# A change to a kernel

A Trainium2 kernel in raw Bass. Each change is traced through the code before it is run; then its result is given, and at the end why.

## The inputs

From the reference program:

~~~python
kernel_name = 'mk_vit_tower_d1_tok_img768_r4_17024e'
~~~

The reference program's inputs, by name, type and shape:

~~~text
x: float32 [16, 3, 96, 96]
L0_tok_ln_weight: float32 [3840]
L0_tok_ln_bias: float32 [3840]
L0_tok_proj_weight: float32 [192, 3840]
L0_tok_proj_bias: float32 [192]
L0_attn_w_qkv: float32 [192, 2304]
L0_attn_scale: float32 [12]
L0_attn_w_out: float32 [768, 192]
L0_attn_b_out: float32 [192]
L0_ffn_Ws: float32 [192, 9]
L0_ffn_bs: float32 [9]
L0_ffn_W1: float32 [9, 192, 768]
L0_ffn_b1: float32 [9, 768]
L0_ffn_W2: float32 [9, 768, 192]
L0_ffn_b2: float32 [9, 192]
~~~

## The kernel

This version passes the check below. Parts that the changes do not touch are left out, as marked.

~~~python
import numpy as np
import concourse.bass as bass
from concourse import mybir
from contextlib import ExitStack
B, C, IMG, PATCH, SIDE = 16, 3, 96, 16, 6
N = SIDE * SIDE
TOK = B * N
D = 192
DH = D // 2
XL = 8
PIX = C * PATCH * 2
HALO = 4 * C * PATCH // XL
ROWS = PIX + HALO
SHIFTS = 5
PATCH_DIM = PATCH * PATCH * C * SHIFTS
HEADS, HD = 12, 64
INNER = HEADS * HD
HP = HEADS // 2
KEEP = int(N * 0.75)
assert N - 1 - KEEP == 8
PAIRS = B // 2
PT = 2 * N
EXP, FF = 9, 768
FM = FF // 128
P = 128
TT = (TOK + P - 1) // P
GS = 64
GROUPS = (TOK + (EXP - 1) * (GS - 1)) // GS
TILES = (GROUPS + 1) // 2
SLOTS = TILES * P
STEPS = (TOK + GS - 1) // GS
ROW = D + 2
BIG = 1e30
EPS = 1e-5
POOL_SLOTS = 6
PROJ_BANK = (4, 5, 6, 1, 4)
HN_BANK = (7, 0, 7, 5, 6)
XN_BANK = (2, 3, 2, 3, 6)
def hidden_bank(s):
    return 2 if s < TILES - 1 else 0
def rows(t):
    return min(P, TOK - t * P)
CONST = {}
# ... lines 44 to 48 left out
CONST_W = _at
def constants():
    t = np.zeros((P, CONST_W), np.float32)
    def col(n):
        return t[:, CONST[n][0]:CONST[n][1]]
# ... lines 54 to 61 left out
    col("steps")[:] = np.tile(np.arange(STEPS) * GS, 8)
# ... lines 63 to 73 left out
def build(nc, xk, pk, ph, lnw, lnb, pb, wqkv, scale, wout, bout, ws, bs, w1, b1, w2, b2, b1c, consts, out):
# ... lines 75 to 78 left out
    ALU = mybir.AluOpType
    ACT = mybir.ActivationFunctionType
    AX = mybir.AxisListType
    xg_dram = nc.dram_tensor("xg_scratch", (SLOTS + TT * P, ROW), fp32).ap()
    acc_dram = nc.dram_tensor("acc_scratch", (TOK + 1, D), fp32).ap()
    with ExitStack() as ctx:
        def sb(name, shape, dt=fp32):
            return ctx.enter_context(nc.sbuf_tensor(name, shape, dt))
        def sem(name):
            return ctx.enter_context(nc.semaphore(name))
        A_W = 2 * EXP * FF + EXP * FM * D
        with nc.sbuf_tensor("region_tokenizer", [P, A_W], fp32) as region:
            pass
        with nc.sbuf_tensor("wq_high", [P, 6 * INNER], fp22) as wq_high_all:
# ... lines 93 to 95 left out
        def take(width, shape, **kw):
            nonlocal at
            v = region[:, at:at + width].rearrange(shape, **kw)
            at += width
            return v
# ... lines 101 to 112 left out
        def const(n, p0=0, p1=P):
            return cst[p0:p1, CONST[n][0]:CONST[n][1]]
# ... lines 115 to 121 left out
        with nc.sbuf_tensor("wq_s", [P, 6 * INNER], fp32) as wq_all:
            pass
        with nc.sbuf_tensor("wq_low", [P, 6 * INNER], fp22) as wq_low_all:
            pass
        wb1_all = sb("second_up_w", [P, 4 * FF])
        common_low = sb("common_up_low", [P, 2 * FF], fp22)[0:DH, :].rearrange("p (k f) -> p k f", k=2)
        wq_s, wq_high, wq_low = (w[0:DH, :].rearrange("p (k n) -> p k n", k=2)
                                 for w in (wq_all, wq_high_all, wq_low_all))
        wo_s = sb("wo_s", [P, HP, D])
        ws_s = sb("ws_s", [DH, 2, EXP])
        b2_s = sb("b2_s", [EXP, D])
        b1_s = sb("b1_s", [P, FM])
# ... lines 134 to 144 left out
        with nc.sbuf_tensor("hnT_high", [DH, 2, TOK], fp22) as hnT_high:
            pass
        xnT = sb("xnT", [DH, 2, TOK])
        hnT_low = sb("hnT_low", [DH, 2, TOK], fp22)
        with nc.sbuf_tensor("qT", [P, HP, TOK], fp32) as qT:
            pass
        wb2_all = sb("second_down_w", [P, 2 * FM * D])
        xn_high = sb("xn_high", [DH, 2, TOK], fp22)
        xn_low = hnT_low
        kT = sb("kT", [P, HP, TOK])
        oT = kT
        hcT = oT[:, :, :]
        with nc.sbuf_tensor("before_common_high", [P, 5000], fp32) as _:
            with nc.sbuf_tensor("common_up_high", [P, 2 * FF], fp22) as common_high_all:
                pass
        common_high = common_high_all[0:DH, :].rearrange("p (k f) -> p k f", k=2)
        work = sb("work", [P, 6912])
        at = 0
        def take2(width, shape, **kw):
            nonlocal at
            v = work[:, at:at + width].rearrange(shape, **kw)
            at += width
            return v
# ... lines 168 to 227 left out
        ps = ctx.enter_context(nc.psum_tensor("ps", [P, 8, 512], fp32))
# ... lines 229 to 239 left out
        neg_scale, high_w, low_w, hT_low, last_probs = sem("neg_scale"), sem("high_weights"), sem("low_weights"), sem("hnT_low"), sem("last_probs")
        common_high_w, common_low_w, xn_high_ev, xn_low_done, w1b0_in, w20_in = (sem(n) for n in (
            "common_high_weights", "common_low_weights", "xn_high", "xn_low", "common_up_second_in", "common_down_in"))
        h_done, h_out_b, s_cleared = sem("h_done"), sem("h_with_b_out"), sem("dots_banks_cleared")
        ln_chain, ve_done, rl_done, hn_done, hT_mm, hT_ev = (sem(n) for n in (
            "ln_chain", "ln_var", "ln_rstd", "hn_done", "hnT_mm", "hnT_ev"))
        qk_mm, v_mm, s_mm, t_mm, av_mm = (sem(n) for n in (
# ... lines 247 to 261 left out
        xT_mm, xT_ev, f1_mm, f1_ev, f2T_mm, f2T_ev, f2_mm, y_ev = (sem(n) for n in (
            "xT_mm", "xT_ev", "up_mm", "gelu_done", "hT_mm", "hT_ev2", "down_mm", "y_ev"))
        meta_in, rows_ready, stored, rows_out = (sem(n) for n in (
            "meta_in", "row_numbers", "common_stored", "rows_out"))
# ... lines 266 to 268 left out
        def wait(eng, s, n):
            if not isinstance(n, int) or n > 0:
                eng.wait_ge(s, n)
        block = ctx.enter_context(nc.Block())
        @block.sync
        def _(sp):
            first = slice(*CONST["count"])
            sp.dma_start(cst[:, first], consts[:, first]).then_inc(count_in, 16)
            for i in range(4):
# ... lines 278 to 280 left out
            for f in range(SHIFTS):
                sp.dma_start(pw[0:PIX, f], pk[:, f]).then_inc(pw_in[f], 16)
                if f == 0:
                    sp.dma_start(pw[PIX:ROWS, 0], ph).then_inc(ph_in, 16)
            rest = slice(0, CONST["count"][0])
            sp.dma_start(cst[:, rest], consts[:, rest]).then_inc(cst_in, 16)
            sp.dma_start(rowv[0:1, 0:D], pb).then_inc(small_in, 16)
# ... lines 288 to 301 left out
            sp.wait_ge(proj_mm, TT)
            sp.dma_start(w1b[0:DH, 0], w1[DH:D, 0]).then_inc(w1b0_in, 16)
            sp.dma_start(w2s[:, 0], w2[:, 0]).then_inc(w20_in, 16)
            sp.dma_start(w1b[0:DH, 1:EXP], w1[DH:D, 1:EXP]).then_inc(w1_in, 16)
            sp.dma_start(w1b[DH:DH + 1, :], b1).then_inc(w1_in, 16)
            sp.dma_start(w2s[:, 1:EXP], w2[:, 1:EXP]).then_inc(w2_in, 16)
            sp.wait_ge(v_mm, PAIRS)
            sp.dma_start(w1a[0:DH, 0], w1[0:DH, 0]).then_inc(wc_in, 16)
            sp.dma_start(w1a[0:DH, 1:EXP], w1[0:DH, 1:EXP]).then_inc(w1_in, 16)
            sp.wait_ge(scattered, 16 * TT)
            def load_tile(s):
                wait(sp, xT_mm, s - 1)
                sp.dma_start(xg[s % 2][:, 0, :], xg_dram[s * P:(s + 1) * P, 0:D]).then_inc(xg_in[s % 2], 16)
# ... lines 315 to 318 left out
            for t in range(TT):
# ... lines 320 to 322 left out
                for to in (acc_dram, out):
                    sp.dma_start(to[t * P:t * P + rows(t), :], acc[0:rows(t), t, :]).then_inc(stored, 16)
            for s in range(4, TILES):
                load_tile(s)
            sp.wait_ge(rows_out, 16 * TILES)
        @block.tensor
        def _(pe):
# ... lines 330 to 358 left out
            def transposes(t, ready, bank):
                pe.wait_ge(hn_done, ready)
                for k in range(2):
                    mm = nc.tensor.transpose(ps[0:DH, bank, k * P:k * P + rows(t)],
                                             hn[0:rows(t), t, k * DH:(k + 1) * DH],
                                             const("ident", 0, rows(t))[:, 0:rows(t)])
                mm.then_inc(hT_mm, 1)
            for t in range(TT):
                if t == 4:
                    pe.wait_ge(h_done, 1)
                for s in range(XL):
                    if s == POOL_SLOTS:
                        pe.wait_ge(fold_pool, 2 * (SHIFTS - 1))
                    if s == XL - 3 and t >= 2:
# ... lines 373 to 376 left out
                        transposes(t - 2, t - 1, HN_BANK[t - 2])
                    mm = nc.tensor.matmul(ps[0:rows(t), PROJ_BANK[t], 0:D],
                                          xc[0:ROWS, s, t * P:t * P + rows(t)], weff[0:ROWS, s, :],
                                          start=(s == 0), stop=(s == XL - 1))
                mm.then_inc(proj_mm, 1)
                if t == 0:
# ... lines 383 to 388 left out
                    for u in range(TT):
                        mm = nc.tensor.matmul(ps[0:rows(u), 3, u:u + 1], sqsum[:, 0, u * P:u * P + rows(u)],
                                              thirty2[:, 0:1], start=True, stop=True)
                    mm.then_inc(var_mm, 1)
# ... lines 393 to 395 left out
            def qk(half_, m):
                for which in range(2):
                    n = (half_ * HP + m) * 2 + which
                    wait(pe, qk_ev, n - 3)
                    for i, (w, x, k) in enumerate(split_terms):
                        mm = nc.tensor.matmul(ps[:, (2, 3, 0, 1)[n % 4], 0:288],
                                              w[:, k, which * INNER + m * P:which * INNER + (m + 1) * P],
                                              x[:, k, half_ * 288:half_ * 288 + 288],
                                              start=(i == 0), stop=(i == len(split_terms) - 1))
                    mm.then_inc(qk_mm, 1)
            def probs_T(s):
                if s < PAIRS - 1:
                    pe.wait_ge(probs, 2 * s + 2)
                else:
                    pe.wait_ge(last_probs, 2)
                for c, bank in enumerate((0, 1, 7)):
                    for g in range(4):
                        mm = nc.tensor.transpose(ps[0:PT, bank, g * P:(g + 1) * P],
                                                 pblk[s % 2][:, 4 * c + g, :], const("ident"))
                    mm.then_inc(t_mm, 1)
            def av(s):
                pe.wait_ge(v_ev, s + 1)
                wait(pe, o_ev, s)
                pe.wait_ge(t_ev, 3 * s + 3)
                for m in range(HP):
                    for odd in range(2):
                        mm = nc.tensor.matmul(ps[64 * odd:64 * odd + 64, 6, m * PT:(m + 1) * PT],
                                              vv[s % 2][0:PT, 2 * m + odd, :], pT[0:PT, odd * HP + m, :, :],
                                              start=True, stop=True)
                mm.then_inc(av_mm, 1)
            def values(s):
                wait(pe, v_ev, s)
                for c in range(2):
                    for i, (w, x, k) in enumerate(split_terms):
                        mm = nc.tensor.matmul(ps[0:PT, 2 + c, 0:384], x[:, k, s * PT:(s + 1) * PT],
                                              w[:, k, 2 * INNER + c * 384:2 * INNER + (c + 1) * 384],
                                              start=(i == 0), stop=(i == len(split_terms) - 1))
                mm.then_inc(v_mm, 1)
# ... lines 434 to 446 left out
            pe.wait_ge(hT_low, 3)
            for m in range(HP):
                qk(0, m)
                if m < 2:
                    transposes(3 + m, 4 + m, HN_BANK[3 + m])
            pe.wait_ge(hT_low, 5)
            for m in range(HP):
                qk(1, m)
                if m in (0, 3):
                    pe.wait_ge(qk_ev, 2 * HP)
                    dots(m // 3)
            pe.wait_ge(qk_ev, 4 * HP - 2)
            pe.wait_ge(low_w, 2)
            values(0)
            pe.wait_ge(qk_ev, 4 * HP)
            dots(2)
            values(1)
            for s in range(3, PAIRS):
                dots(s)
                probs_T(s - 3)
                values(s - 1)
                av(s - 3)
            pe.wait_ge(wo_in, 16)
            def out_proj(t):
                pe.wait_ge(o_ev, min(PAIRS, (t * P + rows(t) + PT - 1) // PT))
                wait(pe, h2_done, t - 1)
                bank = 4 + t % 2
                for m in range(HP):
                    mm = nc.tensor.matmul(ps[0:rows(t), bank, 0:D], oT[:, m, t * P:t * P + rows(t)],
                                          wo_s[:, m, :], start=(m == 0), stop=(m == HP - 1))
                mm.then_inc(om_mm, 1)
            def router(t):
                pe.wait_ge(hT_ev, TT + t + 1)
                for k in range(2):
                    mm = nc.tensor.matmul(ps[0:rows(t), 7, t * EXP:(t + 1) * EXP],
                                          xnT[:, k, t * P:t * P + rows(t)], ws_s[:, k, :],
                                          start=(k == 0), stop=(k == 1))
                mm.then_inc(lg_mm, 1)
            pe.wait_ge(d_ev, PAIRS)
            out_proj(0)
            probs_T(PAIRS - 3)
            values(PAIRS - 1)
            av(PAIRS - 3)
            out_proj(1)
            probs_T(PAIRS - 2)
            out_proj(2)
            av(PAIRS - 2)
            probs_T(PAIRS - 1)
            pe.wait_ge(v_ev, PAIRS)
            transposes(0, TT + 1, XN_BANK[0])
            av(PAIRS - 1)
            transposes(1, TT + 2, XN_BANK[1])
            out_proj(3)
            out_proj(4)
            def common_up(m, half_):
                terms = [(w, x, k) for w, x in ((common_high, xn_high), (common_low, xn_high),
                                                (common_high, xn_low)) for k in range(2)]
                for i, (w, x, k) in enumerate(terms):
                    if i == 4:
                        pe.wait_ge(xn_low_done, (3, TT)[half_])
                    mm = nc.tensor.matmul(ps[:, m % 3 * 2 + half_, 0:288], w[:, k, m * P:(m + 1) * P],
                                          x[:, k, half_ * 288:half_ * 288 + 288],
                                          start=(i == 0), stop=(i == len(terms) - 1))
                mm.then_inc(c1_mm, 1)
            pe.wait_ge(hT_ev, TT + 1)
            pe.wait_ge(xn_low_done, 1)
            transposes(2, TT + 3, XN_BANK[2])
            for t in range(3):
                router(t)
            pe.wait_ge(common_low_w, 2)
            pe.wait_ge(xn_high_ev, 3)
            common_up(0, 0)
            pe.wait_ge(hT_ev, TT + 2)
            pe.wait_ge(xn_low_done, 2)
            transposes(3, TT + 4, XN_BANK[3])
            pe.wait_ge(xn_low_done, 3)
            common_up(1, 0)
            transposes(4, TT + 5, XN_BANK[4])
            router(3)
            router(4)
            pe.wait_ge(xn_high_ev, TT)
            for m in range(FM):
                if m == 1:
                    pe.wait_ge(xn_low_done, 4)
                if m == 2:
                    pe.wait_ge(h2_done, TT)
                if m >= 3:
                    pe.wait_ge(c1_ev, m - 2)
                if m >= 2:
                    common_up(m, 0)
                common_up(m, 1)
                if m == 2:
                    pe.wait_ge(pf_done, TT)
                    for to, table, rhs, first, last in (
                            (ps[:, 6, 0:TT * 8], const("upper"), oh[:, :, 1:EXP], True, False),
                            (ps[:, 6, 0:TT * 8], ones[:, :], pf[:, 0:TT, :], False, True),
                            (ps[:, 6, TT * 8:TT * 8 + 8], ones[:, :], pf[:, TT, :], True, True)):
                        mm = nc.tensor.matmul(to, table, rhs, start=first, stop=last)
                    mm.then_inc(rank_mm, 1)
            pe.wait_ge(cm_done, 2)
            pe.wait_ge(slots_done, 3)
            for t in range(TT):
                mm = nc.tensor.transpose(ps[0:EXP, (7 if t < 4 else 6), t % 4 * P:t % 4 * P + P], cmix[:, t, :], const("ident"))
            mm.then_inc(cT_mm, 1)
            def tile_T(s):
                par = s % 2
                pe.wait_ge(xg_in[par], 16 * (s // 2 + 1))
                wait(pe, xT_ev, s - 1)
                for k in range(2):
                    mm = nc.tensor.transpose(ps[0:DH, (4, 7)[par], k * P:(k + 1) * P],
                                             xg[par][:, 0, k * DH:(k + 1) * DH], const("ident"))
                mm.then_inc(xT_mm, 1)
            def up(s):
                par = s % 2
                e = pe.value_load(texi[0:1, 2 * s:2 * s + 1], min_val=1, max_val=EXP - 1)
                pe.wait_ge(xT_ev, s + 1)
                pe.wait_ge(wb1_ready, s + 1)
                wait(pe, f1_ev, s)
                for c in range(2):
                    cols = slice(c * 384, (c + 1) * 384)
                    for k, (n, w) in enumerate(((DH, w1a), (DH + 1, w1b))):
                        nc.tensor.matmul(ps[0:GS, c, 0:384], xT[par][0:n, k, 0:GS],
                                         w[0:n, bass.ds(e, 1), cols], start=(k == 0), stop=(k == 1))
                        mm = nc.tensor.matmul(ps[GS:P, c, 0:384], xT[par][0:n, k, GS:P],
                                              wb1[par][0:n, k, cols], start=(k == 0), stop=(k == 1))
                mm.then_inc(f1_mm, 1)
            def hidden_T(s):
                pe.wait_ge(f1_ev, s + 1)
                b = hidden_bank(s)
                if b == 2:
                    wait(pe, f2T_ev, s)
                for m in range(FM):
                    mm = nc.tensor.transpose(ps[:, b + m // 3, m % 3 * P:(m % 3 + 1) * P], hs[s % 2][:, m, :],
                                             const("ident"))
                mm.then_inc(f2T_mm, 1)
            def down(s):
                par = s % 2
                e = pe.value_load(texi[0:1, 2 * s:2 * s + 1], min_val=1, max_val=EXP - 1)
                pe.wait_ge(f2T_ev, s + 1)
                pe.wait_ge(wb2_ready, s + 1)
                wait(pe, y_ev, s - 1)
                for m in range(FM):
                    nc.tensor.matmul(ps[0:GS, 5 + par, 0:D], hT[par][:, m, 0:GS], w2s[:, bass.ds(e, 1), m, :],
                                     start=(m == 0), stop=(m == FM - 1))
                    mm = nc.tensor.matmul(ps[GS:P, 5 + par, 0:D], hT[par][:, m, GS:P], wb2[par][:, m, :],
                                          start=(m == 0), stop=(m == FM - 1))
                mm.then_inc(f2_mm, 1)
            pe.wait_ge(c1_ev, FM)
            for t in range(TT):
# ... lines 596 to 605 left out
                for m in range(FM):
                    mm = nc.tensor.matmul(ps[0:rows(t), 2 + t % 2, 0:D], hcT[:, m, t * P:t * P + rows(t)],
                                          w2s[:, 0, m, :], start=(m == 0), stop=(m == FM - 1))
                mm.then_inc(c2_mm, 1)
                if t == 0:
                    pe.wait_ge(cT_ev, 2)
                nc.tensor.matmul(ps[0:rows(t), 5 + t % 2, 0:D], cT[0:EXP, t, 0:rows(t)], b2_s[:, :],
                                 start=True, stop=True).then_inc(b2_mm, 1)
            pe.wait_ge(w2_in, 16)
# ... lines 615 to 627 left out
        def _(dve):
# ... lines 629 to 668 left out
            def low_weights(n0, n1):
                nc.vector.tensor_tensor(out=wq_low[:, :, n0:n1], in0=wq_s[:, :, n0:n1],
                                        in1=wq_high[:, :, n0:n1].bitcast(fp32), op=ALU.subtract)\
                    .then_inc(low_w, 1)
            dve.wait_ge(high_w, 1)
# ... lines 674 to 682 left out
            def norm(t, which, chain):
                n = rows(t)
                nc.vector.bn_stats(st[0:n, t, :], h[0:n, t, :]).then_inc(ln_chain, 1)
                dve.wait_ge(ln_chain, chain + 1)
                nc.vector.bn_aggr(mv[0:n, t, :], st[0:n, t, :]).then_inc(ln_chain, 1)
                dve.wait_ge(ln_chain, chain + 2)
                nc.vector.tensor_scalar(ve[0:n, t, :], mv[0:n, t, 1:2], EPS, None, ALU.add)\
                    .then_inc(ve_done, 1)
                return chain + 2
            def normed(t, which):
                n = rows(t)
                dve.wait_ge(rl_done, which * TT + t + 1)
                nc.vector.tensor_scalar(hn[0:n, t, 0:D], h[0:n, t, :], mv[0:n, t, 0:1], rl[0:n, t, :],
                                        ALU.subtract, ALU.mult).then_inc(hn_done, 1)
            def hnT_low_out(t):
                n = rows(t)
                dve.wait_ge(hT_ev, t + 1)
                nc.vector.tensor_tensor(
                    out=hnT_low[:, :, t * P:t * P + n],
                    in0=ps[0:DH, HN_BANK[t], 0:2 * P].rearrange("p (k n) -> p k n", k=2)[:, :, 0:n],
                    in1=hnT_high[:, :, t * P:t * P + n].bitcast(fp32), op=ALU.subtract).then_inc(hT_low, 1)
            dve.wait_ge(bias_ev, 1)
            for t in range(TT):
                if t == 3:
                    hnT_low_out(0)
                if t == 4:
                    hnT_low_out(1)
                    hnT_low_out(2)
                n = rows(t)
                dve.wait_ge(proj_mm, t + 1)
                nc.vector.scalar_tensor_tensor(out=h[0:n, t, :], in0=ps[0:n, PROJ_BANK[t], 0:D],
# ... lines 714 to 732 left out
            def negated_dots(s):
                dve.wait_ge(s_mm, s + 1)
                wait(dve, dropped, s)
                nc.vector.tensor_tensor(
                    out=dd.rearrange("p (o m) n -> p o m n", o=2)[:, :, :, ::-1],
                    in0=ps[:, 4:6, 0:HP * N].rearrange("p o (m n) -> p o m n", m=HP),
                    in1=const("diag").unsqueeze(1).unsqueeze(1).broadcast_to([P, 2, HP, N]), op=ALU.add)\
                    .then_inc(d_ev, 1)
            def select(s):
                dve.wait_ge(d_ev, s + 1)
                nc.vector.tensor_reduce(sraw[:, 0, :], dd.rearrange("p h n -> p n h"), axis=AX.X,
                                        op=ALU.add).then_inc(se_sum, 1)
                for g in range(HEADS):
                    ins = nc.vector.max(out=mx[:, g, :], in_=dd[:, g, :])
                ins.then_inc(top8, 1)
            def drop(s, par):
                dve.wait_ge(se_sum, s + 1)
                dve.wait_ge(top8, s + 1)
                nc.vector.scalar_tensor_tensor(out=se[:, 0, :], in0=sraw[:, 0, :], scalar=-1.0 / HEADS,
                                               in1=const("diag_out"), op0=ALU.mult, op1=ALU.add)\
                    .then_inc(se_done, 1)
                for g in range(HEADS):
                    ins = nc.vector.match_replace(out=rr[par][:, g, :], in_to_replace=mx[:, g, :],
                                                  in_values=dd[:, g, :], imm_value=BIG)
                ins.then_inc(dropped, 1)
            def row_max(s, par):
                dve.wait_ge(logit, s + 1)
                nc.vector.tensor_reduce(rowm[:, :, 0:1], rr[par], axis=AX.X, op=ALU.max).then_inc(rmax, 1)
            def row_sums(s, par):
                dve.wait_ge(expd, s + 1)
                nc.vector.tensor_reduce(sums[:, :, 0:1], ee[par], axis=AX.X, op=ALU.add).then_inc(summed, 1)
                dve.wait_ge(summed, s + 1)
                wait(dve, probs, 2 * s)
                nc.vector.reciprocal(inv, sums).then_inc(invd, 1)
            def pair(s, par):
                negated_dots(s)
                row_sums(s - 2, par)
                select(s)
                row_max(s - 1, 1 - par)
                drop(s, par)
            negated_dots(0)
            select(0)
            drop(0, 0)
            negated_dots(1)
            select(1)
            row_max(0, 0)
            drop(1, 1)
            pair(2, 0)
            pair(3, 1)
            with dve.Fori(2, PAIRS // 2) as i:
                for par in range(2):
                    pair(2 * i + par, par)
            def residual(t):
                n = rows(t)
                dve.wait_ge(om_mm, t + 1)
                nc.vector.tensor_tensor(out=h[0:n, t, :], in0=ps[0:n, 4 + t % 2, 0:D], in1=h[0:n, t, :],
                                        op=ALU.add).then_inc(h2_done, 1)
            dve.wait_ge(h_out_b, 2)
            dve.wait_ge(dropped, PAIRS)
            dve.wait_ge(se_done, PAIRS)
            nc.vector.tensor_tensor(out=rr[1], in0=se.broadcast_to([P, HEADS, N]), in1=rr[1],
                                    op=ALU.subtract).then_inc(logit, 1)
            row_sums(PAIRS - 2, 0)
            row_max(PAIRS - 1, 1)
            dve.wait_ge(rmax, PAIRS)
            nc.vector.tensor_tensor(out=rr[1], in0=rr[1], in1=rowm.broadcast_to([P, HEADS, N]),
                                    op=ALU.subtract).then_inc(shifted, 1)
            residual(0)
            row_sums(PAIRS - 1, 1)
            dve.wait_ge(invd, PAIRS)
            dve.wait_ge(t_mm, 3 * PAIRS - 6)
            for b in range(2):
                r = slice(64 * b, 64 * b + 64)
                nc.vector.tensor_tensor(out=pblk[1][r, :, b * N:(b + 1) * N], in0=ee[1][r, :, ::-1],
                                        in1=inv[r].broadcast_to([64, HEADS, N]), op=ALU.mult)\
                    .then_inc(last_probs, 1)
            residual(1)
            def common_low_out(k):
                dve.wait_ge((wc_in, w1b0_in)[k], 16)
                dve.wait_ge(common_high_w, 2 - k)
                nc.vector.tensor_tensor(out=common_low[:, k, :], in0=(w1a, w1b)[k][0:DH, 0, :],
                                        in1=common_high[:, k, :].bitcast(fp32), op=ALU.subtract)\
                    .then_inc(common_low_w, 1)
            def xn_low_out(t):
                n = rows(t)
                dve.wait_ge(xn_high_ev, t + 1)
                nc.vector.tensor_tensor(
                    out=xn_low[:, :, t * P:t * P + n],
                    in0=ps[0:DH, XN_BANK[t], 0:2 * P].rearrange("p (k n) -> p k n", k=2)[:, :, 0:n],
                    in1=xn_high[:, :, t * P:t * P + n].bitcast(fp32), op=ALU.subtract).then_inc(xn_low_done, 1)
            for t in range(TT):
                n = rows(t)
                if t == 3:
                    common_low_out(1)
                    common_low_out(0)
                    xn_low_out(0)
                    xn_low_out(1)
                if t >= 2:
                    residual(t)
                dve.wait_ge(h2_done, t + 1)
                chain = norm(t, 1, chain)
                if t >= 1:
                    normed(t - 1, 1)
            normed(TT - 1, 1)
            for t in range(2, TT):
                xn_low_out(t)
            for i in range(2):
                ins = nc.vector.memset(xT[i][DH:DH + 1, 1, :], 1.0)
            ins.then_inc(set_up, 1)
            n_route = 0
            def link(ins):
                nonlocal n_route
                n_route += 1
                ins.then_inc(route, 1)
                dve.wait_ge(route, n_route)
            dve.wait_ge(lg_mm, TT)
            nc.vector.tensor_tensor(out=lg[:, 0:4, :], in0=ps[:, 7, 0:4 * EXP].rearrange("p (t e) -> p t e", e=EXP),
                                    in1=bs_s.broadcast_to([P, 4, EXP]), op=ALU.add)
            link(nc.vector.tensor_tensor(out=lg[0:64, 4:5, :],
                                         in0=ps[0:64, 7, 4 * EXP:5 * EXP].rearrange("p (t e) -> p t e", e=EXP),
                                         in1=bs_s[0:64], op=ALU.add))
            link(nc.vector.tensor_reduce(lm[:, :, :], lg[:, :, :], axis=AX.X, op=ALU.max))
            nc.vector.tensor_tensor(out=le[:, :, :], in0=lg[:, :, :], in1=lm[:, :, :].broadcast_to([P, TT, EXP]),
                                    op=ALU.subtract).then_inc(lsub, 1)
            for t in range(TT):
                ins = nc.vector.max(out=mx8[:, t, :], in_=lg[:, t, :])
            link(ins)
            for t in range(TT):
                ins = nc.vector.max_index(out=ix8[:, t, :], in_max=mx8[:, t, :], in_values=lg[:, t, :])
            link(ins)
            link(nc.vector.tensor_copy(ixf[:, :, :], ix8[:, :, 0:1]))
            nc.vector.tensor_tensor(out=oh[:, :, :], in0=ixf[:, :, :].broadcast_to([P, TT, EXP]),
                                    in1=const("iota").unsqueeze(1).broadcast_to([P, TT, EXP]),
                                    op=ALU.is_equal).then_inc(oh_done, 1)
            dve.wait_ge(oh_done, 1)
            nc.vector.tensor_copy(pf[:, 1, :], oh[:, 0, 1:EXP]).then_inc(pf_done, 1)
            for t in range(1, TT):
                dve.wait_ge(pf_done, t)
                nc.vector.tensor_tensor(out=pf[:, t + 1, :], in0=pf[:, t, :], in1=oh[:, t, 1:EXP], op=ALU.add)\
                    .then_inc(pf_done, 1)
            nc.vector.tensor_scalar(routed[:, :, :], oh[:, :, 0:1], -1.0, 1.0, ALU.mult, ALU.add)
            dve.wait_ge(le_exp, 1)
            link(nc.vector.tensor_reduce(ls[:, :, :], le[:, :, :], axis=AX.X, op=ALU.add))
            link(nc.vector.reciprocal(pr[:, :, :], ls[:, :, :]))
            link(nc.vector.tensor_tensor(out=pe_w[:, :, :], in0=pr[:, :, :], in1=routed[:, :, :], op=ALU.mult))
            link(nc.vector.tensor_scalar(ome[:, :, :], pe_w[:, :, :], -1.0, 1.0, ALU.mult, ALU.add))
            nc.vector.tensor_tensor(out=cmix[:, :, 1:EXP], in0=oh[:, :, 1:EXP],
                                    in1=pe_w[:, :, :].broadcast_to([P, TT, EXP - 1]), op=ALU.mult)\
                .then_inc(cm_done, 1)
            nc.vector.tensor_copy(cmix[:, :, 0:1], ome[:, :, :]).then_inc(cm_done, 1)
            dve.wait_ge(rank_mm, 1)
            link(nc.vector.tensor_copy(nsum[:, :, 0], ps[:, 6, TT * 8:TT * 8 + 8]))
            link(nc.vector.tensor_tensor(out=over[:, :, :], in0=nsum[:, :, :].broadcast_to([P, 8, STEPS]),
                                         in1=const("steps").rearrange("p (e k) -> p e k", e=8),
                                         op=ALU.is_gt))
            link(nc.vector.tensor_reduce(ntile[:, :, :], over[:, :, :], axis=AX.X, op=ALU.add))
            link(nc.vector.tensor_tensor(out=prod[:, :, :],
                                         in0=ntile[:, :, :].rearrange("p e o -> p o e").broadcast_to([P, 8, 8]),
                                         in1=const("tri").rearrange("p (e k) -> p e k", e=8), op=ALU.mult))
            link(nc.vector.tensor_reduce(cum[:, :, :], prod[:, :, :], axis=AX.X, op=ALU.add))
            link(nc.vector.tensor_tensor(out=base[:, 0, :], in0=cum[:, :, 0], in1=ntile[:, :, 0],
                                         op=ALU.subtract))
            link(nc.vector.tensor_scalar(base[:, 0, :], base[:, 0, :], float(GS), None, ALU.mult))
            link(nc.vector.tensor_tensor(out=rb[:, :, :],
                                         in0=ps[:, 6, 0:TT * 8].rearrange("p (t e) -> p t e", e=8),
                                         in1=base[:, :, :].broadcast_to([P, TT, 8]), op=ALU.add))
            link(nc.vector.tensor_tensor(out=rb2[:, :, :], in0=rb[:, :, :], in1=oh[:, :, 1:EXP], op=ALU.mult))
            nc.vector.tensor_tensor(out=spare[:, :, 0], in0=oh[:, :, 0], in1=const("spare"), op=ALU.mult)
            link(nc.vector.tensor_reduce(slot[:, :, :], rb2[:, :, :], axis=AX.X, op=ALU.add))
            link(nc.vector.tensor_tensor(out=slot_s[:, :, :], in0=slot[:, :, :], in1=spare[:, :, :], op=ALU.add))
# ... lines 903 to 911 left out
            def second_up(s):
                e = dve.value_load(texi[0:1, 2 * s + 1:2 * s + 2], min_val=1, max_val=EXP - 1)
                wait(dve, f1_mm, s - 1)
                for k, (n, w) in enumerate(((DH, w1a), (DH + 1, w1b))):
                    ins = nc.vector.tensor_copy(wb1[s % 2][0:n, k, :], w[0:n, bass.ds(e, 1), :])
                ins.then_inc(wb1_ready, 1)
            def second_down(s):
                e = dve.value_load(texi[0:1, 2 * s + 1:2 * s + 2], min_val=1, max_val=EXP - 1)
                wait(dve, f2_mm, s - 1)
                nc.vector.tensor_copy(wb2[s % 2], w2s[:, bass.ds(e, 1), :, :]).then_inc(wb2_ready, 1)
            def xT_out(s):
                dve.wait_ge(xT_mm, s + 1)
                wait(dve, f1_mm, s - 1)
                nc.vector.tensor_copy(xT[s % 2][0:DH], ps[0:DH, (4, 7)[s % 2], 0:2 * P]
                                      .rearrange("p (k n) -> p k n", k=2)).then_inc(xT_ev, 1)
            def hT_out(s):
                dve.wait_ge(f2T_mm, s + 1)
                wait(dve, f2_mm, s - 1)
                nc.vector.tensor_copy(hT[s % 2].rearrange("p (c m) n -> p c (m n)", c=2), ps[:, hidden_bank(s):hidden_bank(s) + 2, 0:384])\
                    .then_inc(f2T_ev, 1)
            def y_out(s):
                par = s % 2
                dve.wait_ge(f2_mm, s + 1)
                dve.wait_ge(ag_in[par], 16 * (s // 2 + 1))
                wait(dve, rows_out, 16 * (s - 1))
                nc.vector.scalar_tensor_tensor(out=ys[par][:, 0, :], in0=ps[:, 5 + par, 0:D],
                                               scalar=meta[:, s, 0:1], in1=ag[par][:, 0, :], op0=ALU.mult,
                                               op1=ALU.add).then_inc(y_ev, 1)
# ... lines 940 to 949 left out
            for t in range(TT):
                if t >= TT - 2:
                    xT_out(t - TT + 2)
                n = rows(t)
                dve.wait_ge(c2_mm, t + 1)
                nc.vector.scalar_tensor_tensor(out=acc[0:n, t, :], in0=ps[0:n, 2 + t % 2, 0:D], scalar=ome[0:n, t, :],
# ... lines 956 to 962 left out
            for s in range(TILES):
# ... lines 964 to 966 left out
                if 1 <= s < TILES - 1:
                    y_out(s - 1)
                hT_out(s)
                if 1 <= s < TILES - 1:
                    second_down(s + 1)
# ... lines 972 to 974 left out
        def _(act):
            act.wait_ge(lnw_in, 32)
            act.wait_ge(pw_in[0], 16)
            act.wait_ge(ph_in, 16)
            for s in range(XL):
                nc.scalar.activation(weff[0:ROWS, s, :], pw[0:ROWS, 0, s, :], ACT.Copy,
                                           scale=lnw_s[0:ROWS, s:s + 1]).then_inc(first_w, 1)
            act.wait_ge(xc_done, 2)
            for s in range(XL):
                nc.scalar.activation(sq[0:ROWS, s, :], xc[0:ROWS, s, :], ACT.Square).then_inc(sq_done, 1)
            act.wait_ge(bias4_mm, 1)
            nc.scalar.activation(bias4[:, :], ps[:, 2, 0:D], ACT.Copy).then_inc(bias4_ev, 1)
            act.wait_ge(sq4_mm, 1)
            nc.scalar.activation(sqsum.rearrange("p o (a n) -> p (o a) n", a=2), ps[:, 6:8, 0:288], ACT.Copy)\
                .then_inc(sqsum_done, 1)
            act.wait_ge(wq_in, 16)
            for n0, n1 in ((0, 2 * INNER), (2 * INNER, 3 * INNER)):
                nc.scalar.activation(wq_high[:, :, n0:n1], wq_s[:, :, n0:n1], ACT.Copy).then_inc(high_w, 1)
            def hT_out(i, t, bank, to):
                act.wait_ge(hT_mm, i + 1)
                n = rows(t)
                nc.scalar.activation(to[:, :, t * P:t * P + n],
                                     ps[0:DH, bank, 0:2 * P].rearrange("p (k n) -> p k n", k=2)[:, :, 0:n],
                                     ACT.Copy).then_inc(hT_ev, 1)
            for t in range(3):
                hT_out(t, t, HN_BANK[t], hnT_high)
            act.wait_ge(neg_scale, 1)
            for half_ in range(2):
                for m in range(HP):
                    if half_ == 0 and m in (1, 2):
                        hT_out(2 + m, 2 + m, HN_BANK[2 + m], hnT_high)
                    for which in range(2):
                        n = (half_ * HP + m) * 2 + which
                        act.wait_ge(qk_mm, n + 1)
                        nc.scalar.activation((qT, kT)[which][:, m, half_ * 288:half_ * 288 + 288],
                                             ps[:, (2, 3, 0, 1)[n % 4], 0:288], ACT.Copy,
                                             scale=(nscq[:, m:m + 1], 1.0)[which]).then_inc(qk_ev, 1)
            def v_out(s, par):
                act.wait_ge(v_mm, s + 1)
                wait(act, av_mm, s - 1)
                nc.scalar.activation(vv[par][0:PT].rearrange("p (c h) d -> p c (h d)", c=2), ps[0:PT, 2:4, 0:384],
                                     ACT.Copy).then_inc(v_ev, 1)
            def pT_out(s):
                for c, bank in enumerate((0, 1, 7)):
                    act.wait_ge(t_mm, 3 * s + c + 1)
                    if c == 0:
                        wait(act, av_mm, s)
                    nc.scalar.activation(
                        pT[0:PT, 4 * c:4 * c + 4, :, :],
                        ps[0:PT, bank, :].rearrange("p (g b n) -> p g b n", g=4, b=2)[:, :, :, 0:N],
                        ACT.Copy).then_inc(t_ev, 1)
            def o_out(s):
                act.wait_ge(av_mm, s + 1)
                nc.scalar.activation(oT[:, :, bass.ds(s * PT, PT)],
                                     ps[:, 6, 0:HP * PT].rearrange("p (m n) -> p m n", m=HP), ACT.Copy)\
                    .then_inc(o_ev, 1)
            def exps(s, par):
                act.wait_ge(shifted, s + 1)
                wait(act, probs, 2 * s - 2)
                nc.scalar.activation(ee[par], rr[par], ACT.Exp).then_inc(expd, 1)
            exps(0, 0)
            v_out(0, 0)
            v_out(1, 1)
            def pair(s, par):
                pT_out(s - 3)
                exps(s - 2, par)
                o_out(s - 3)
                v_out(s - 1, 1 - par)
            pair(3, 1)
            pair(4, 0)
            with act.Fori(2, PAIRS // 2) as i:
                for par in range(2):
                    pair(2 * i + 1 + par, 1 - par)
            exps(PAIRS - 1, 1)
            def common_high_out(k):
                act.wait_ge((wc_in, w1b0_in)[k], 16)
                nc.scalar.activation(common_high[:, k, :], (w1a, w1b)[k][0:DH, 0, :], ACT.Copy)\
                    .then_inc(common_high_w, 1)
            pT_out(PAIRS - 2)
            o_out(PAIRS - 2)
            act.wait_ge(zeros_out, 48)
            common_high_out(1)
            pT_out(PAIRS - 1)
            o_out(PAIRS - 1)
            common_high_out(0)
            for t in range(TT):
                hT_out(TT + t, t, XN_BANK[t], xnT)
                n = rows(t)
                nc.scalar.activation(xn_high[:, :, t * P:t * P + n],
                                     ps[0:DH, XN_BANK[t], 0:2 * P].rearrange("p (k n) -> p k n", k=2)[:, :, 0:n],
                                     ACT.Copy).then_inc(xn_high_ev, 1)
            act.wait_ge(lsub, 1)
            nc.scalar.activation(le[:, :, :], le[:, :, :], ACT.Exp).then_inc(le_exp, 1)
            for m in range(FM):
                act.wait_ge(c1_mm, 2 * m + 2 if m else 3)
                nc.scalar.activation(hcT[:, m, :].rearrange("p (a n) -> p a n", a=2),
                                     ps[:, m % 3 * 2:m % 3 * 2 + 2, 0:288], ACT.Gelu,
                                     bias=b1_s[:, m:m + 1]).then_inc(c1_ev, 1)
            for s in range(TILES):
                act.wait_ge(f1_mm, s + 1)
                wait(act, f2T_mm, s - 1)
                nc.scalar.activation(hs[s % 2].rearrange("p (c m) n -> p c (m n)", c=2), ps[:, 0:2, 0:384],
                                     ACT.Gelu).then_inc(f1_ev, 1)
        @block.gpsimd
        def _(pool):
            for i in range(2):
                nc.gpsimd.memset(pblk[i][:, :, :], 0.0).then_inc(zeroed, 1)
            pool.wait_ge(zeroed, 2)
            nc.gpsimd.memset(empty[:, :, :], 0.0).then_inc(empty_set, 1)
            pool.wait_ge(empty_set, 1)
            nc.gpsimd.memset(empty[:, :, D + 1:ROW], float(TOK)).then_inc(empty_set, 1)
            pool.wait_ge(first_w, XL)
            for f in range(1, SHIFTS):
                pool.wait_ge(pw_in[f], 16)
                wait(pool, fold_pool, 2 * f - 2)
                c = slice(f * XL + POOL_SLOTS, (f + 1) * XL)
                nc.gpsimd.tensor_tensor(out=scaled[0:PIX], in0=pw[0:PIX, f, POOL_SLOTS:, :],
                                        in1=lnw_s[0:PIX, c].unsqueeze(2).broadcast_to([PIX, XL - POOL_SLOTS, D]),
                                        op=ALU.mult).then_inc(fold_pool, 1)
                pool.wait_ge(fold_pool, 2 * f - 1)
                nc.gpsimd.tensor_tensor(out=weff[0:PIX, POOL_SLOTS:, :], in0=scaled[0:PIX],
                                        in1=weff[0:PIX, POOL_SLOTS:, :], op=ALU.add).then_inc(fold_pool, 1)
            pool.wait_ge(set_up, 2)
            pool.wait_ge(var_ev, 1)
            nc.gpsimd.tensor_tensor(out=rs[:, :, 0], in0=var[:, :, 0], in1=half[:, :].broadcast_to([P, TT]),
                                    op=ALU.pow).then_inc(rs_done, 1)
            def rstd(i, t):
                pool.wait_ge(ve_done, i + 1)
                n = rows(t)
                nc.gpsimd.tensor_tensor(out=rl[0:n, t, :], in0=ve[0:n, t, :], in1=half[0:n, :],
                                        op=ALU.pow).then_inc(rl_done, 1)
            for t in range(TT):
                rstd(t, t)
            pool.wait_ge(zeros_out, 48)
            pool.wait_ge(cst_in, 16)
            def logits(s, par):
                pool.wait_ge(dropped, s + 1)
                pool.wait_ge(se_done, s + 1)
                nc.gpsimd.tensor_tensor(out=rr[par], in0=se.broadcast_to([P, HEADS, N]), in1=rr[par],
                                        op=ALU.subtract).then_inc(logit, 1)
            def less_max(s, par):
                pool.wait_ge(rmax, s + 1)
                wait(pool, probs, 2 * s)
                nc.gpsimd.tensor_tensor(out=rr[par], in0=rr[par], in1=rowm.broadcast_to([P, HEADS, N]),
                                        op=ALU.subtract).then_inc(shifted, 1)
            def normalise(s, par):
                pool.wait_ge(expd, s + 1)
                pool.wait_ge(invd, s + 1)
                pool.wait_ge(logit, min(PAIRS - 1, s + 2) if isinstance(s, int) else s + 2)
                wait(pool, t_mm, 3 * s - 3)
                for b in range(2):
                    r = slice(64 * b, 64 * b + 64)
                    nc.gpsimd.tensor_tensor(out=pblk[par][r, :, b * N:(b + 1) * N], in0=ee[par][r, :, ::-1],
                                            in1=inv[r].broadcast_to([64, HEADS, N]), op=ALU.mult)\
                        .then_inc(probs, 1)
            logits(0, 0)
            less_max(0, 0)
            logits(1, 1)
            def pair(s, par):
                normalise(s - 2, par)
                less_max(s - 1, 1 - par)
                logits(s, par)
# ... lines 1137 to 1151 left out
            for t in range(TT):
                n = rows(t)
                nc.gpsimd.indirect_dma_start(
                    out=xg_dram, out_offset=bass.IndirectOffsetOnAxis(ap=idx_s[0:n, t:t + 1], axis=0),
# ... lines 1156 to 1158 left out
            def common_rows(s):
                wait(pool, y_ev, s - 1)
                nc.gpsimd.indirect_dma_start(
                    out=ag[s % 2][:, 0, :], out_offset=None, in_=acc_dram,
                    in_offset=bass.IndirectOffsetOnAxis(ap=row_i[:, s:s + 1], axis=0)).then_inc(ag_in[s % 2], 16)
# ... lines 1164 to 1173 left out
def kernel(x, L0_tok_ln_weight, L0_tok_ln_bias, L0_tok_proj_weight, L0_tok_proj_bias, L0_attn_w_qkv,
# ... lines 1175 to 1178 left out
    def whole(a):
        return np.ascontiguousarray(a)
    xi = np.asarray(x).reshape(B, C, IMG, IMG)
    xp = np.pad(xi, ((0, 0), (0, 0), (1, 1), (1, 1)))
    def patches(dy, dx):
        v = xp[:, :, 1 + dy:1 + dy + IMG, 1 + dx:1 + dx + IMG]
        return v.reshape(B, C, SIDE, PATCH, SIDE, PATCH).transpose(1, 3, 5, 0, 2, 4).reshape(
            C, PATCH, PATCH, TOK)
    def halo(left, right, top, bottom):
        s = np.stack([left, right, top, bottom])
        return s.reshape(4, C, 2, 8, -1).transpose(1, 3, 0, 2, 4).reshape(HALO, XL, -1)
# ... lines 1190 to 1193 left out
    def by_pixel(a):
        w = np.moveaxis(np.asarray(a), -1, 0).reshape(PATCH, PATCH, SHIFTS, C, -1).transpose(2, 3, 0, 1, 4)
        z = np.pad(w, ((0, 0), (0, 0), (1, 1), (1, 1), (0, 0)))
        to = ((0, 0), (0, 1), (0, -1), (1, 0), (-1, 0))
        body = np.stack([z[f, :, 1 + dy:1 + dy + PATCH, 1 + dx:1 + dx + PATCH]
                         for f, (dy, dx) in enumerate(to)])
        body = body.reshape(SHIFTS, PIX, XL, -1).transpose(1, 0, 2, 3)
        edge = halo(w[1][:, :, 0], w[2][:, :, PATCH - 1], w[3][:, 0], w[4][:, PATCH - 1])
        return body, edge
    def vector(a):
        body, edge = by_pixel(np.asarray(a).reshape(1, -1))
        table = np.zeros((ROWS, SHIFTS, XL), body.dtype)
        table[:PIX] = body[..., 0]
        table[PIX:, 0] = edge[..., 0]
        return table.reshape(ROWS, SHIFTS * XL)
# ... lines 1209 to 1211 left out
    arrays = {
        "xk": xk, "pk": pk, "ph": ph, "lnw": vector(L0_tok_ln_weight), "lnb": vector(L0_tok_ln_bias),
        "pb": np.asarray(L0_tok_proj_bias).reshape(1, D),
        "wqkv": np.asarray(L0_attn_w_qkv).reshape(2, DH, 3 * INNER).transpose(1, 0, 2),
        "scale": np.repeat(np.asarray(L0_attn_scale).reshape(HP, 2).T, HD, axis=0),
        "wout": np.asarray(L0_attn_w_out).reshape(HP, P, D).transpose(1, 0, 2),
        "bout": np.asarray(L0_attn_b_out).reshape(1, D),
        "ws": np.asarray(L0_ffn_Ws).reshape(2, DH, EXP).transpose(1, 0, 2),
        "bs": np.asarray(L0_ffn_bs).reshape(1, EXP),
        "w1": w1, "b1": np.asarray(L0_ffn_b1).reshape(1, EXP, FF), "w2": w2, "b2": np.asarray(L0_ffn_b2),
# ... lines 1222 to 1226 left out
    args = [nc.dram_tensor(k, v.shape, mybir.dt.from_np(v.dtype), kind="ExternalInput").ap()
            for k, v in arrays.items()]
    out = nc.dram_tensor("out_dram", (TOK + 1, D), mybir.dt.float32, kind="ExternalOutput").ap()
# ... lines 1230 to 1233 left out
~~~

## The check

Each version is built for the chip and then run in the instruction-level simulator with its race detector on. The run must end, and the outputs must be finite and agree with the reference within bounds. A version can fail by a data race, a semaphore race, a deadlock, NaN or inf, wrong values, a read of memory that it has not written, or a refusal by the build. The simulator fills memory that was never written with NaN and refuses most reads of bytes that still belong to an earlier tile.

## Change 1, to the kernel above

~~~diff
--- before.py
+++ after.py
@@ -509,7 +509,6 @@
                                           start=(i == 0), stop=(i == len(terms) - 1))
                 mm.then_inc(c1_mm, 1)
             pe.wait_ge(hT_ev, TT + 1)
-            pe.wait_ge(xn_low_done, 1)
             transposes(2, TT + 3, XN_BANK[2])
             for t in range(3):
                 router(t)
@@ -517,9 +516,8 @@
             pe.wait_ge(xn_high_ev, 3)
             common_up(0, 0)
             pe.wait_ge(hT_ev, TT + 2)
-            pe.wait_ge(xn_low_done, 2)
             transposes(3, TT + 4, XN_BANK[3])
-            pe.wait_ge(xn_low_done, 3)
+            pe.wait_ge(hT_ev, TT + 3)
             common_up(1, 0)
             transposes(4, TT + 5, XN_BANK[4])
             router(3)
@@ -527,7 +525,7 @@
             pe.wait_ge(xn_high_ev, TT)
             for m in range(FM):
                 if m == 1:
-                    pe.wait_ge(xn_low_done, 4)
+                    pe.wait_ge(hT_ev, TT + 4)
                 if m == 2:
                     pe.wait_ge(h2_done, TT)
                 if m >= 3:
@@ -814,27 +812,27 @@
                                         in1=common_high[:, k, :].bitcast(fp32), op=ALU.subtract)\
                     .then_inc(common_low_w, 1)
             def xn_low_out(t):
-                n = rows(t)
+                tile = slice(t * P, t * P + rows(t))
                 dve.wait_ge(xn_high_ev, t + 1)
-                nc.vector.tensor_tensor(
-                    out=xn_low[:, :, t * P:t * P + n],
-                    in0=ps[0:DH, XN_BANK[t], 0:2 * P].rearrange("p (k n) -> p k n", k=2)[:, :, 0:n],
-                    in1=xn_high[:, :, t * P:t * P + n].bitcast(fp32), op=ALU.subtract).then_inc(xn_low_done, 1)
+                nc.vector.tensor_tensor(out=xn_low[:, :, tile], in0=xnT[:, :, tile],
+                                        in1=xn_high[:, :, tile].bitcast(fp32), op=ALU.subtract)\
+                    .then_inc(xn_low_done, 1)
             for t in range(TT):
                 n = rows(t)
                 if t == 3:
                     common_low_out(1)
-                    common_low_out(0)
                     xn_low_out(0)
                     xn_low_out(1)
+                    common_low_out(0)
                 if t >= 2:
                     residual(t)
                 dve.wait_ge(h2_done, t + 1)
                 chain = norm(t, 1, chain)
                 if t >= 1:
                     normed(t - 1, 1)
+            xn_low_out(2)
             normed(TT - 1, 1)
-            for t in range(2, TT):
+            for t in range(3, TT):
                 xn_low_out(t)
             for i in range(2):
                 ins = nc.vector.memset(xT[i][DH:DH + 1, 1, :], 1.0)
@@ -1059,10 +1057,9 @@
             common_high_out(0)
             for t in range(TT):
                 hT_out(TT + t, t, XN_BANK[t], xnT)
-                n = rows(t)
-                nc.scalar.activation(xn_high[:, :, t * P:t * P + n],
-                                     ps[0:DH, XN_BANK[t], 0:2 * P].rearrange("p (k n) -> p k n", k=2)[:, :, 0:n],
-                                     ACT.Copy).then_inc(xn_high_ev, 1)
+                act.wait_ge(hT_ev, TT + t + 1)
+                tile = slice(t * P, t * P + rows(t))
+                nc.scalar.activation(xn_high[:, :, tile], xnT[:, :, tile], ACT.Copy).then_inc(xn_high_ev, 1)
             act.wait_ge(lsub, 1)
             nc.scalar.activation(le[:, :, :], le[:, :, :], ACT.Exp).then_inc(le_exp, 1)
             for m in range(FM):
~~~

### Trace

1. The hunks, in the diff's order.
- PE: drops `xn_low_done >= 1` before `transposes(2)`, which writes bank 2.
- PE: drops `xn_low_done >= 2` before `transposes(3)` (bank 3). Before `common_up(1, 0)` (bank 2), `xn_low_done >= 3` becomes `hT_ev >= TT + 3`.
- PE: at m == 1, `xn_low_done >= 4` becomes `hT_ev >= TT + 4`, before `common_up(1, 1)` (bank 3).
- DVE: `xn_low_out` reads `xnT` in SBUF instead of PSUM. `common_low_out(0)` moves behind `xn_low_out(1)`. `xn_low_out(2)` moves ahead of `normed(4, 1)`.
- ACT: `xn_high` is copied from `xnT` after `act.wait_ge(hT_ev, TT + t + 1)`.

2. Numbers. TOK = 576, TT = 5, rows = 128, 128, 128, 128, 64. XN_BANK = (2, 3, 2, 3, 6). ACT increments `hT_ev` five times for `hnT_high` (t = 0..2, then m = 1, 2 give 3, 4). The `xnT` copy of tile t therefore brings it to 6 + t = TT + t + 1. `hT_mm` counts 5 first-phase transposes, then 6..10 in the order t = 0..4, matching `act.wait_ge(hT_mm, i + 1)` with i = TT + t. `hT_ev` and `xn_high_ev` come from ACT alone and `xn_low_done` from DVE alone, in order of t. The Trainium skill, PSUM page, gives the ScalarE and VectorE queues as strict FIFO, so each count names one instruction.

3. Who still reads the XN banks? After the change only `hT_out(TT + t, t, XN_BANK[t], xnT)` does; the `xn_high` copy and `xn_low_out` have left PSUM. Next writer of each bank:
- Tile 0, bank 2: `transposes(2)`, behind `pe.wait_ge(hT_ev, TT + 1)` = 6, the copy of tile 0. Ordered.
- Tile 1, bank 3: `transposes(3)`, behind `hT_ev >= 7`, the copy of tile 1. Ordered.
- Tile 2, bank 2: `common_up(1, 0)` writes bank 1 % 3 * 2 + 0 = 2, behind `hT_ev >= 8`. Ordered, and `router(2)` had waited for 8 already.
- Tile 3, bank 3: `common_up(1, 1)` writes bank 3, behind `hT_ev >= 9`.
- Tile 4, bank 6: the rank matmuls at m == 2, after `router(4)` waited `hT_ev >= 10`. Previously `xn_low_done >= TT` in `common_up(0, 1)` covered the DVE read, and that wait remains.
Every bank reuse has its wait.

4. Did the dropped waits carry other DVE work to PE? `xn_low_done >= 1` and `>= 2` implied `residual(2)` and `common_low_out`. `transposes(2)` waits `hn_done >= 8`, which is `normed(2, 1)`, issued at t = 3 after both `xn_low_out(0)` and `xn_low_out(1)`. `transposes(3)` waits `hn_done >= 9`, later still. The old `xn_low_done >= 3` ahead of `transposes(4)` into bank 6 is implied too: `hn_done >= 10` is `normed(4, 1)`, which now follows `xn_low_out(2)`. The last reader of bank 6 is `o_out(7)`, and `out_proj(4)` waited `o_ev >= min(8, (512 + 64 + 71) // 72 = 8)`. Banks 4 and 5 for `common_up(2, ·)` keep `h2_done >= TT`. Nothing needed was lost.

5. New ACT read of `xnT`. `hT_out` writes `xnT[:, :, tile]` and increments `hT_ev`; `act.wait_ge(hT_ev, TT + t + 1)` stands before the copy, with values 6, 8 and 10 for t = 0, 2 and 4. The same-engine read-after-write is ordered by a semaphore. For t = 4 the slice is 512:576, inside TOK, and `hT_out` wrote exactly those 64 columns. Shapes are [96, 2, n] on both sides, fp32 SBUF in and fp22 out, the operand pairing of the `wq_high` copy from `wq_s`. The neighbouring ACT instruction, `hT_out(t + 1)`, writes a disjoint slice.

6. New DVE read of `xnT`. `dve.wait_ge(xn_high_ev, t + 1)` follows the `xn_high` copy, which itself waited for `hT_ev`, so the `xnT` write is ordered through that chain. PE's `router` only reads `xnT`. Both inputs are SBUF and start at partition 0. The Trainium skill, VectorE page, ties the hang and the refusal NCC_IBIR297 to differing start partitions, which do not arise here. `xnT` is allocated by `sb` and holds its own bytes. The ACT copy is fp32 to fp32, so `xnT - xn_high` gives the residual as before, with at most a rounding-level change that the low term absorbs.

7. Writes to `xn_low`, which is `hnT_low`. Its last PE reader is `values(PAIRS - 1)`. `xn_low_out(0)` waits `xn_high_ev >= 1`, which follows `hT_mm >= 6`, the transpose issued after `pe.wait_ge(v_ev, PAIRS)`. The overwrite is safe by that chain.

8. Readers of `xn_low` and `common_low`. Half 0 covers columns 0:288, tiles 0 to 2, and waits `xn_low_done >= 3` at i == 4. Half 1 waits for 5. `common_low_w >= 2` still needs both calls, whatever their place. `common_high_w` counts k = 1 first and k = 0 second, matching `2 - k`.

9. Can the new DVE order deadlock? At t = 3:
- `common_low_out(1)` needs `common_high_out(1)`, early on ACT.
- `xn_low_out(0)` and `(1)` need `transposes(0)` and `(1)`, which wait `hn_done` 6 and 7, issued at t = 1 and t = 2. ACT reaches the loop after `o_out(7)` and `common_high_out(0)`, which need `av(7)` and `wc_in`. None of these waits on DVE work past t = 2.
- `common_low_out(0)` is then satisfied at once.
- `residual(3)` and `residual(4)` need `out_proj(3)` (`h2_done >= 2`) and `out_proj(4)` (`h2_done >= 3`), both met.

The moved `xn_low_out(2)` needs `transposes(2)`, which needs `hT_ev >= 6` and `hn_done >= 8`, both earlier. PE then stops in `common_up(0, 0)` for `xn_low_done >= 3`, which that call supplies. `transposes(3)` needs 9 (`normed(3, 1)`, earlier). `transposes(4)` needs 10, which comes right after `xn_low_out(2)`. `xn_low_out(3)` and `(4)` follow from ACT's copies. No cycle forms, and `xn_low_done` ends at 2 + 1 + 2 = 5.

10. New DVE neighbours. `xn_low_out(2)` sits between `normed(3, 1)` and `normed(4, 1)`, which touch `h`, `hn`, `mv` and `rl`; it touches none of these. `normed(4, 1)` keeps its `rl_done` wait. `xn_low_out(1)` and `common_low_out(0)` write different tensors.

11. `dots`, `constants`, `split_terms` and parts of `kernel` are left out; the traced steps rest on the printed lines.

12. Weighing. No race, ambiguous wait, cycle or illegal operand was found, and no space is added. The riskiest new access is the PE overwrite of bank 2 by `common_up(1, 0)` while ACT copies tile 2, closed by `pe.wait_ge(hT_ev, TT + 3)`. Next is the DVE read of `xnT`, closed through `act.wait_ge(hT_ev, TT + t + 1)` and `xn_high_ev`. The version is expected to pass.

Verdict before the run: it passes the check (chance of passing: 90 in 100).

### Result

The version passed the check.

## Why change 1 passed

A near version failed with a data race:

~~~text
PsumBankConflict: PSUM bank conflict (core 0): DVE READ(ps) and the earlier Activation READ(ps) both use PSUM bank 2, partitions 0-31, and nothing orders them: the earlier instruction is Activation instruction #101 and engine DVE is only synchronized with Activation instructions through #100.
Prior Instruction I-3366 : ACT Activation wait:S[hnT_mm]>=6 out=[dt.float32@xnT_set:[[1152, 96], [576, 2], [1, 128]]] in=[dt.float32@ps_set+1024:[[4096, 96], [1, 256]], 0, 1, 0] func=ActivationFunctionType.Copy  update:S[hnT_ev]++1
[cut]
~~~

From that version to this one (the hunks that bear on the fault; 3 others are left out):

~~~diff
--- before.py
+++ after.py
@@ -815,10 +813,9 @@
                     .then_inc(common_low_w, 1)
             def xn_low_out(t):
-                n = rows(t)
+                tile = slice(t * P, t * P + rows(t))
                 dve.wait_ge(xn_high_ev, t + 1)
-                nc.vector.tensor_tensor(
-                    out=xn_low[:, :, t * P:t * P + n],
-                    in0=ps[0:DH, XN_BANK[t], 0:2 * P].rearrange("p (k n) -> p k n", k=2)[:, :, 0:n],
-                    in1=xn_high[:, :, t * P:t * P + n].bitcast(fp32), op=ALU.subtract).then_inc(xn_low_done, 1)
+                nc.vector.tensor_tensor(out=xn_low[:, :, tile], in0=xnT[:, :, tile],
+                                        in1=xn_high[:, :, tile].bitcast(fp32), op=ALU.subtract)\
+                    .then_inc(xn_low_done, 1)
             for t in range(TT):
                 n = rows(t)
@@ -1060,10 +1057,8 @@
             common_high_out(0)
             for t in range(TT):
-                act.wait_ge(hT_mm, TT + t + 1)
-                n = rows(t)
-                nc.scalar.activation(xn_high[:, :, t * P:t * P + n],
-                                     ps[0:DH, XN_BANK[t], 0:2 * P].rearrange("p (k n) -> p k n", k=2)[:, :, 0:n],
-                                     ACT.Copy).then_inc(xn_high_ev, 1)
                 hT_out(TT + t, t, XN_BANK[t], xnT)
+                act.wait_ge(hT_ev, TT + t + 1)
+                tile = slice(t * P, t * P + rows(t))
+                nc.scalar.activation(xn_high[:, :, tile], xnT[:, :, tile], ACT.Copy).then_inc(xn_high_ev, 1)
             act.wait_ge(lsub, 1)
             nc.scalar.activation(le[:, :, :], le[:, :, :], ACT.Exp).then_inc(le_exp, 1)
~~~

The weak place is the hand-off of the `XN_BANK` tiles among ACT, DVE and PE. The deciding rule, from the message and from the Trainium skill, "PSUM — Partial Sum Buffer", is that two engines on one bank × quadrant must be ordered, read against read included.

In the near version ACT copied `xn_high` from PSUM first and ran `hT_out(TT + t, t, XN_BANK[t], xnT)` second. `dve.wait_ge(xn_high_ev, t + 1)` therefore covered only the first read. I-3366 is the second: it waits `hnT_mm >= 6` (tile 0), reads `ps_set+1024` (2 × 512, bank 2) and writes `xnT`. It is Activation #101, and DVE was synchronized through #100, likely the `xn_high` copy. The DVE reader is cut from the message and is likely `xn_low_out(0)`. The original kernel had the same DVE read, protected because `hT_out` came first and `xn_high_ev` came from ACT's last read of the bank.

Here `in0=xnT[:, :, tile]` takes DVE off these banks, and with the `xn_high` copy also reading `xnT`, `hT_out` is their only reader. `act.wait_ge(hT_ev, TT + t + 1)` orders the `xnT` write before the `xn_high` copy, and `xn_high_ev` carries that order to DVE. PE's rewrites of banks 2, 3, 2 and 3 follow `hT_ev` 6, 7, 8 and 9, and bank 6 follows 10 through `router(4)`. A chip run is not run.

The trace in hindsight. Two clauses do not hold, and neither changes the verdict. Step 6 says that `xnT` holds its own bytes, but the scope of `hnT_high`, of the same shape, closes just before `xnT` is allocated, so `xnT` can lie on the bytes of `hnT_high`; this is harmless, because the `hT_out` write is unchanged and follows `pe.wait_ge(v_ev, PAIRS)` through `hT_mm >= 6`. Step 11 says that the traced steps rest on the printed lines, which is false for steps 4, 7 and 9, as shown below. Step 3 decided it: `hT_out` is the sole reader of the XN banks, and each PE rewrite waits on `hT_ev`. Steps 5 and 6 closed the new `xnT` reads. The trace never named the ACT-read against DVE-read conflict that the near version hit, though step 3 removes it. Step 12's `hT_ev >= TT + 3` repeats the 8 that `router(2)` already waits for, as step 3 noted. Steps 4 and 9 assumed five first-phase `hn_done` increments from left-out lines, and step 7 rested on the left-out `split_terms`. The run settles, for the simulator only, the fp22 copy from `xnT`, the accuracy and the absence of a cycle.

To carry over: when reads of a PSUM bank are reordered or moved between ACT and DVE, check that the semaphore each engine waits on covers the other engine's last access to that bank, reads included. When a reader moves to SBUF, check that the waits guarding the bank's next PE write now count the remaining reader.
